# A change to a kernel

A Trainium2 kernel in raw Bass. Each change is traced through the code before it is run; then its result is given, and at the end why.

## The inputs

From the reference program:

~~~python
kernel_name = 'mk_perceiver_d1_seqx_r4_f44c73'
~~~

The reference program's inputs, by name, type and shape:

~~~text
x: float32 [16, 64, 512]
ctx_512: float32 [16, 1601, 128]
L0_xattn_Wq: float32 [512, 512]
L0_xattn_Wkv_expand: float32 [1024, 128]
L0_xattn_Wout: float32 [512, 512]
L0_attn_q_a_w: float32 [192, 512]
L0_attn_q_a_ln_w: float32 [192]
L0_attn_q_b_w: float32 [5120, 192]
L0_attn_kv_a_w: float32 [192, 512]
L0_attn_kv_a_ln_w: float32 [128]
L0_attn_kv_b_w: float32 [5120, 128]
L0_attn_o_w: float32 [512, 1280]
L0_ffn_gate_w: float32 [64, 512]
L0_ffn_gate_up_proj: float32 [64, 512, 384]
L0_ffn_down_proj: float32 [64, 192, 512]
L0_ffn_shared_gate_w: float32 [384, 512]
L0_ffn_shared_up_w: float32 [384, 512]
L0_ffn_shared_down_w: float32 [512, 384]
~~~

## The kernel

This version passes the check below. Parts that the changes do not touch are left out, as marked.

~~~python
from contextlib import ExitStack
import numpy as np
import concourse.bass as bass
from concourse import mybir
B, SQ, D = 16, 64, 512
TOK = B * SQ
P = 128
NT = TOK // P
KD = D // P
XH, XD, XL = 16, 32, 128
MH, DN, DR, DV = 20, 192, 64, 64
QR, KL = 192, 128
E, TOPK, CAP, FI = 64, 6, 128, 192
SI = 2 * FI
H3 = FI // 3
R = 4
# ... lines 17 to 19 left out
C_ID, C_MASK, C_BEFORE, C_IOTA, C_ONES = 0, 128, 256, 384, 512
C_COS, C_SIN, C_TOK = 640, 704, 768
C_SPARE, C_EPS5, C_EPS6, C_HEAD, C_COLS = 776, 777, 778, 779, 784
# ... lines 23 to 50 left out
        for lag, kind in ((1, "R"), (2, "T"), (3, "A")):
# ... lines 52 to 54 left out
def job(t, *names):
    return [("job", n, t) for n in names]
def keys(t, *groups):
    return [("K", ("A", g), t) for g in groups]
def second_and_next(t, cross=True, start=True):
    b = [(("B", k), t) for k in range(MH // 4)]
    a = [(("A", k), t + 1) for k in range(XH // 4)]
    if cross:
        units = [a[0], a[1], b[0], b[1], a[2], b[2], a[3], b[3], b[4]]
        between = {0: job(t, "r0", "l0"), 1: job(t, "l1", "v2_0") + keys(t + 1, 2), 2: job(t, "r1"), 3: job(t, "l2") + keys(t + 1, 3),
                   4: job(t, "r2"), 5: job(t, "l3"), 6: job(t, "l4"), 7: job(t, "v2_1"), 8: job(t, "v2_2")}
        if start:
# ... lines 67 to 76 stand in the diff
    o += attend(units, between)
    del o[o.index(("R",) + b[4]) + 1:]
    if start:
        o += job(t + 2, "xT", "v")
    o += [("T",) + b[3], ("A",) + (a[3] if cross else b[2])]
    o += [("T",) + b[4]] if cross else job(t, "d2") + [("T",) + b[4]]
    if cross:
        o += job(t + 1, "o")
    o += [("A",) + b[3], ("A",) + b[4]]
# ... lines 86 to 105 stand in the diff
    o += attend([(("A", k), 0) for k in range(XH // 4)],
                {1: keys(0, 2), 2: [("ctx", "ctx", 1)] + keys(0, 3) + job(0, "M0"), 3: job(0, "M1"), 4: job(0, "M2"), 5: job(0, "M3")})
    o += job(0, "M4", "M5", "M6", "M7")
    o += job(1, "xT", "v") + job(0, "o") + [("stat", "ln2", 0), ("norm", "ln2", 0)] + job(0, "x2T", "M8")
    return o + job(1, "k") + keys(1, 0, 1) + job(0, "a") + job(1, "q") + job(0, "M9")
O2_BEGIN = 6
# ... lines 112 to 118 stand in the diff
NJOBS, NUNITS = len(NTH["job"]), len(NTH["S"])
assert PER_LOOP["job"] % 2 == 0 and PER_LOOP["S"] % 6 == 0
def nth(kind, name, i, t):
    if type(i) is int:
# ... lines 123 to 126 left out
def build(nc, x, ctxT, consts, wqT, wkvT, woutT, waT, lnq, lnkv, wqb, wqrT, wkb, wvbT, woT,
          gateT, gate_up, down, sgT, suT, sdT, out):
    fp32, u32 = mybir.dt.float32, mybir.dt.uint32
    ALU, ACT, AX = mybir.AluOpType, mybir.ActivationFunctionType, mybir.AxisListType
    hold = ExitStack()
    with hold:
        x3n_rows = nc.dram_tensor("x3n_rows", [ROWS, D], fp32).ap()
# ... lines 134 to 136 left out
        cst = sb("cst", [P, C_COLS])
        x_all = sb("x_all", [P, NT, D])
        x3nT = sb("x3nT", [P, KD, TOK])
        small = sb("small", [P, 64])
        ARENA = 43700
        arena = sb("arena", [P, ARENA])
        used = [0]
        def take(*shape):
            n = int(np.prod(shape))
            v = arena[:, used[0]:used[0] + n]
            used[0] += n
            assert used[0] <= ARENA, used
            if len(shape) == 2:
                v = v.rearrange("p (a b) -> p a b", b=shape[1])
            elif len(shape) == 3:
                v = v.rearrange("p (a b c) -> p a b c", b=shape[1], c=shape[2])
            return v
# ... lines 154 to 159 left out
        dead_at_last_tile = used[0]
# ... lines 161 to 166 left out
        hid_first = take(SI // P, 512)
# ... lines 168 to 171 left out
        used[0] = mark
        WoT, v2, qr, c2T, ql = take(MH // 2, D), take(MH * DV), take(MH // 2, P), take(MH // 2, P), take(MH, P)
        qc0, qc1, klT = take(P), take(P), take(P)
        assert used[0] <= end_attention
        used[0] = 0
        WgT, WsgT, WsuT = take(KD, E), take(KD, SI), take(KD, SI)
        assert used[0] <= dead_at_last_two
# ... lines 179 to 198 stand in the diff
        scratch = take(NT * TOPK, E)
        used[0] = mark + NT * TOPK * P
        odd_sums = arena[:, used[0]:used[0] + NT * D].rearrange("p (a b) -> p a b", b=D)
        pair = take(NT * TOPK, 2, E)
# ... lines 203 to 210 left out
        mx8, sum8, rsum8 = small[:, 32:40], small[:, 40:48], small[:, 48:56]
        ident, mask = cst[:, C_ID:C_ID + P], cst[:, C_MASK:C_MASK + P]
# ... lines 213 to 215 left out
        job_bank, s_bank, t_bank, a_bank = (bank_pair(n) for n in ("job_bank", "s_bank", "t_bank", "a_bank"))
        PER = {}
        def sem(name, per=0):
            s = hold.enter_context(nc.semaphore(name))
            PER[name] = per
            return s, name
# ... lines 222 to 231 left out
        loaded = {n: sem(f"loaded_{n}") for n in (
# ... lines 233 to 235 left out
        copied = [sem(f"copied{k}") for k in range(2)]
# ... lines 237 to 244 left out
        av_ready, av_copied = sem("av_ready"), sem("av_copied")
        dve_chain = sem("dve_chain")
        rows_stored = sem("rows_stored")
        rows_gone = sem("rows_gone")
        zeros_stored = sem("zeros_stored")
        def bank_of(i, name, t):
            return job_bank[nth("job", name, i, t) % 2]
        def jobs(i, n):
            return n // 2 + 1 if type(i) is int else i * (PER_LOOP["job"] // 2) + (n // 2 + 1)
        def wait_filled(eng, i, name, t):
            n = nth("job", name, i, t)
            eng.wait_ge(filled[n % 2][0], jobs(i, n))
        def wait_copied(eng, i, *names, free_for=None):
            latest = {}
            if free_for is not None:
                n = nth("job", free_for[0], i, free_for[1]) - 2
                latest[n % 2] = n
            for name, t in names:
                n = nth("job", name, i, t)
                latest[n % 2] = max(n, latest.get(n % 2, n))
            for slot, n in sorted(latest.items()):
                if n >= 0:
                    eng.wait_ge(copied[slot][0], jobs(i, n))
        JOBS_IN = [(NJOBS + 1) // 2, NJOBS // 2]
# ... lines 269 to 272 left out
        def all_steps(eng, do):
            for kind, name, t in FIRST:
                do(0, kind, name, t)
            with eng.Fori(0, REPEATS) as i:
                for kind, name, t in LOOP:
# ... lines 278 to 293 stand in the diff
        gx_loaded = [sem(f"gx_loaded{r}", 16) for r in range(R)]
        gx_turned, gxT_copied = sem("gx_turned", R), sem("gxT_copied", R)
        gu_filled, silu_done, hid_ready = sem("gu_filled", R), sem("silu_done", R), sem("hid_ready", R)
        rows_copied = sem("rows_copied")
        eo_filled, eo_ready = sem("eo_filled", R), sem("eo_ready", R)
        added = [sem(f"added{k}", 8 * R) for k in range(2)]
        even_loaded = [sem(f"even_loaded{h}") for h in range(2)]
        odd_loaded = [sem(f"odd_loaded{t}") for t in range(NT)]
        out_ready = sem("out_ready")
        out_stored = sem("out_stored")
        block = hold.enter_context(nc.Block())
        @block.sync
        def _(sp):
            sp.sem_inc(rows_gone[0], 1)
            xt = x.rearrange("(t p) d -> p t d", p=P)
            sp.dma_start(cst[:], consts).then_inc(loaded["consts"][0], 16)
            sp.dma_start(x_all[:, 0], xt[:, 0]).then_inc(loaded["x0"][0], 16)
            sp.dma_start(ctxT_all[:, 0:2 * P], ctxT[:, 0:2 * P]).then_inc(loaded["ctx0"][0], 16)
            sp.dma_start(WkvT, wkvT).then_inc(loaded["wkv"][0], 16)
            sp.dma_start(WqT, wqT.rearrange("(k p) n -> p k n", p=P)).then_inc(loaded["wq"][0], 16)
            sp.dma_start(x_all[:, 1], xt[:, 1]).then_inc(loaded["x1"][0], 16)
            for c in range(2):
                h = slice(c * MH // 2, (c + 1) * MH // 2)
                for dst, src in ((wqb0[:, h], wqb[0:P, h]), (wkb0[:, h], wkb[0:P, h]),
                                 (wqb1[0:DN - P, h], wqb[P:DN, h]), (wkb1[0:DN - P, h], wkb[P:DN, h])):
                    sp.dma_start(dst, src).then_inc(loaded[f"qkb{c}"][0], 16)
            for name, dst, src in (
# ... lines 321 to 324 left out
                    ("x2", x_all[:, 2:NT], xt[:, 2:NT]), ("ctx2", ctxT_all[:, 2 * P:], ctxT[:, 2 * P:])):
                sp.dma_start(dst, src).then_inc(loaded[name][0], 16)
            wait_filled(sp, 0, "M9", 0)
            sp.dma_start(WoT, woT.rearrange("(k p) n -> p k n", p=P)).then_inc(loaded["wo"][0], 16)
# ... lines 329 to 334 stand in the diff
                    rows = x3n_rows[tokens(i, t), :]
                    sp.dma_start(rows, xn3).then_inc(rows_stored[0], 16)
                    sp.wait_ge(rows_stored[0], 16 * (t + 1) if type(i) is int else i * 32 + 16 * (t + 1))
                    sp.sem_inc(rows_gone[0], 1)
                if type(i) is int and (kind, t) == ("job", NT - 2):
                    if name == "aT":
                        wait_filled(sp, 0, "q", NT - 1)
                        wait_filled(sp, 0, "k", NT - 1)
                        sp.dma_start(WsgT, sgT.rearrange("(k p) n -> p k n", p=P)).then_inc(loaded["sg"][0], 16)
                        sp.dma_start(WsuT, suT.rearrange("(k p) n -> p k n", p=P)).then_inc(loaded["su"][0], 16)
                        sp.dma_start(WgT, gateT.rearrange("(k p) n -> p k n", p=P)).then_inc(loaded["gate"][0], 16)
# ... lines 346 to 368 stand in the diff
                for r in range(R):
                    sp.wait_ge(eo_filled[0], i * R + (r + 1 - R))
                    load_expert(i, r)
            sp.wait_ge(added[0][0], 16 * E // 2)
            for h in range(2):
                half = slice(h * NT // 2, (h + 1) * NT // 2)
                sp.dma_start(x_all[:, half], sums[0][h * TOK // 2:(h + 1) * TOK // 2].rearrange("(t p) d -> p t d", p=P)
                             ).then_inc(even_loaded[h][0], 16)
            sp.wait_ge(added[1][0], 16 * E // 2)
            for t in range(NT):
                sp.dma_start(odd_sums[:, t], sums[1][t * P:(t + 1) * P]).then_inc(odd_loaded[t][0], 16)
            for t in range(NT):
                sp.wait_ge(out_ready[0], t + 1)
                sp.dma_start(out[t * P:(t + 1) * P], x_all[:, t]).then_inc(out_stored[0], 16)
            sp.wait_ge(out_stored[0], 16 * NT)
        @block.gpsimd
        def _(pool):
# ... lines 386 to 389 left out
            pool.wait_ge(loaded["consts"][0], 16)
            pool.wait_ge(loaded["ctx0"][0], 16)
            def step(i, kind, name, t):
                if kind == "ctx":
                    if t + (type(i) is not int) > 0:
                        wait_filled(pool, i, "k", t - 1)
                        if type(i) is not int:
                            pool.wait_ge(loaded["ctx2"][0], 16)
                            stand()
                    nc.gpsimd.tensor_copy(ctx_cur, ctxT_all[:, tokens(i, t)]).then_inc(ctx_ready[0], 1)
                elif kind == "K":
# ... lines 401 to 407 left out
                    nc.gpsimd.tensor_tensor(
                        kz[:, hg % 2], kT[:, hg].unsqueeze(1).to_broadcast([P, 4, P]),
                        cst[:, C_HEAD:C_HEAD + 4].unsqueeze(2).to_broadcast([P, 4, P]), ALU.mult).then_inc(kz_ready[0], 1)
                elif kind == "R":
                    n = nth("S", name, i, t)
                    wait_unit(pool, rden_ready, name, i, t)
# ... lines 414 to 429 stand in the diff
                stand()
            def gather(i, r, n):
                pool.wait_ge(gx_turned[0], i * R + (r + 1 - R))
                rows_in_place(gather_rows[:, r:r + 1], i * R + r, n)
# ... lines 434 to 436 left out
            def add(i, r, n):
                pool.wait_ge(eo_ready[0], at(eo_ready, i, r + 1))
                rows_in_place(add_rows[:, r:r + 1], i * R + r, n)
                nc.gpsimd.indirect_dma_start(
                    sums[r % 2], bass.IndirectOffsetOnAxis(add_rows[:, r:r + 1], 0), eo[:, r], None,
                    compute_op=ALU.add).then_inc(added[r % 2][0], 16)
            pool.wait_ge(rows_known[0], 1)
# ... lines 444 to 462 left out
        def _(act):
            act.wait_ge(loaded["consts"][0], 16)
            def step(i, kind, name, t):
                def to(dst, src=None):
                    wait_filled(act, i, name, t)
                    n = nth("job", name, i, t)
                    return nc.scalar.copy(dst, job_bank[n % 2][:, :] if src is None else src).then_inc(copied[n % 2][0], 1)
# ... lines 470 to 483 left out
                elif kind == "A":
# ... lines 485 to 490 left out
                    last.then_inc(av_copied[0], 1)
                elif kind == "job":
                    if name[0] == "M":
                        n, m = nth("job", name, i, t), int(name[1])
                        bank = job_bank[n % 2][:, :].rearrange("p (a b c) -> p a b c", a=2, c=P)
                        wait_filled(act, i, name, t)
                        nc.scalar.copy(M0[:, 2 * m:2 * m + 2], bank[:, 0])
                        nc.scalar.copy(M1[0:QR - P, 2 * m:2 * m + 2], bank[0:QR - P, 1]).then_inc(copied[n % 2][0], 1)
# ... lines 499 to 502 left out
                    elif name == "a":
                        bank = bank_of(i, name, t)
                        wait_filled(act, i, name, t)
                        nc.scalar.activation(junk[:, 0:QR], bank[:, 0:QR], ACT.Square, accum_out=ss[:, 0:1])
                        nc.scalar.activation(junk[:, QR:QR + KL], bank[:, QR:QR + KL], ACT.Square, accum_out=ss[:, 1:2]).then_inc(rms_sum[0], 1)
# ... lines 508 to 517 stand in the diff
                    elif name[0] == "r":
                        m = int(name[1])
                        w = min(4, MH // 2 - 4 * m)
                        to(flat(qr[:, 4 * m:4 * m + w]), bank_of(i, name, t)[:, 0:w * P])
                    elif name[0] == "l" and int(name[1]) % 2 == 0:
                        m = int(name[1])
# ... lines 524 to 543 stand in the diff
                if type(i) is not int or i * R + r >= 2:
                    act.wait_ge(gu_filled[0], i * R + (r - 1))
                nc.scalar.copy(gxT[:, r % 2], t_bank[r % 2][:, :]).then_inc(gxT_copied[0], 1)
            def experts(i):
                for r in range(R):
# ... lines 549 to 553 left out
                    nc.scalar.activation(silu_e[0:H3, r % 2], s_bank[r % 2][0:H3, 0:3 * P], ACT.Silu).then_inc(silu_done[0], 1)
            act.wait_ge(table_turned[0], 1)
# ... lines 556 to 561 left out
        def _(dve):
            for n in ("consts", "x0"):
                dve.wait_ge(loaded[n][0], 16)
# ... lines 565 to 570 left out
            def step(i, kind, name, t):
                in_loop = type(i) is not int
                def chained(ins):
                    links[0] += 1
                    ins.then_inc(dve_chain[0], 1)
                    dve.wait_ge(dve_chain[0], i * LINKS_PER_LOOP + links[0] if in_loop else links[0])
# ... lines 577 to 580 left out
                def to(dst, src=None):
                    wait_filled(dve, i, name, t)
                    n = nth("job", name, i, t)
                    nc.vector.tensor_copy(dst, job_bank[n % 2][:, :] if src is None else src).then_inc(copied[n % 2][0], 1)
# ... lines 585 to 593 left out
                elif kind == "norm":
# ... lines 595 to 598 left out
                    dst = {"ln1": xn1, "ln2": xn2, "ln3": xn3}[name]
                    nc.vector.tensor_scalar(dst, residual(i, t), mv[name][:, 0:1], rstd[name],
                                            ALU.subtract, ALU.mult).then_inc(ln_done[name][0], 1)
                elif kind == "S":
# ... lines 603 to 610 left out
                    nc.vector.tensor_scalar(nmx[:, n % 3], mx[:, n % 3], -scale_of[name[0]], None, ALU.mult).then_inc(masked_ready[0], 1)
                elif kind == "R":
                    n = nth("S", name, i, t)
                    wait_unit(dve, exp_done, name, i, t)
                    nc.vector.reciprocal(rden[:, n % 3], den[:, n % 3]).then_inc(rden_ready[0], 1)
                elif kind == "T":
# ... lines 617 to 619 left out
                    nc.vector.tensor_copy(flat(probsT[:, n % 2]), t_bank[n % 2][:, :]).then_inc(pT_copied[0], 1)
                elif kind == "job":
                    bank, slot = bank_of(i, name, t), nth("job", name, i, t) % 2
# ... lines 623 to 627 left out
                        to(flat(xnT))
                    elif name == "q":
                        to(flat(qT))
                    elif name[0] == "l" and int(name[1]) % 2 == 1:
# ... lines 632 to 641 stand in the diff
                        nc.vector.tensor_tensor(x_all[:, m], x_all[:, m], bank[:, :], ALU.add).then_inc(copied[slot][0], 1)
                    elif name in ("o", "o2"):
                        wait_filled(dve, i, name, t)
                        nc.vector.tensor_tensor(residual(i, t), residual(i, t), bank[:, :], ALU.add).then_inc(copied[slot][0], 1)
                    elif name == "a":
# ... lines 647 to 657 left out
                        nc.vector.tensor_scalar(an[:, QR:QR + KL], bank[:, QR:QR + KL], rrms[:, 1:2], None, ALU.mult).then_inc(copied[slot][0], 1)
                    elif name == "aT":
                        wait_filled(dve, i, name, t)
                        nc.vector.tensor_scalar(qc0, bank[:, 0:P], lnq0, None, ALU.mult)
                        nc.vector.tensor_scalar(qc1[0:QR - P], bank[0:QR - P, P:2 * P], lnq1[0:QR - P], None, ALU.mult)
# ... lines 663 to 668 stand in the diff
                step(0, kind, name, t)
            assert links[0] == FIRST_LINKS
            for n in ("lnq0", "lnq1", "lnkv", "x2"):
                dve.wait_ge(loaded[n][0], 16)
            dve.wait_ge(zeros_ready[0], 2)
            with dve.Fori(0, REPEATS) as i:
                for kind, name, t in LOOP:
                    step(i, kind, name, t)
# ... lines 677 to 743 stand in the diff
                g = silu_e[0:H3, r % 2].rearrange("p (m t) -> p m t", t=P)
                u = s_bank[r % 2][H3:2 * H3, 0:3 * P].rearrange("p (m t) -> p m t", t=P)
                nc.vector.tensor_tensor(hid_e[0:H3, r % 2].rearrange("p (m t) -> p m t", t=P), g[:, 0:3:2], u[:, 0:3:2], ALU.mult)
                nc.vector.tensor_tensor(hid_e[H3:2 * H3, r % 2, 0:P], g[:, 1], u[:, 1], ALU.mult).then_inc(hid_ready[0], 1)
            def output(i, r):
# ... lines 749 to 753 left out
                nc.vector.tensor_scalar(eo[:, r], job_bank[r % 2][:, :], w, None, ALU.mult).then_inc(eo_ready[0], 1)
# ... lines 755 to 763 left out
            for t in range(NT):
                dve.wait_ge(even_loaded[t // (NT // 2)][0], 16)
                dve.wait_ge(odd_loaded[t][0], 16)
                nc.vector.tensor_tensor(x_all[:, t], x_all[:, t], odd_sums[:, t], ALU.add).then_inc(out_ready[0], 1)
        @block.tensor
        def _(pe):
            mm = nc.tensor.matmul
            met = set()
            def loads(*names):
                for n in names:
                    if n not in met:
                        met.add(n)
                        pe.wait_ge(loaded[n][0], 16 * (4 if n[:3] == "qkb" else 1))
            def job(i, name, t):
                n = nth("job", name, i, t)
                bank, slot = job_bank[n % 2], n % 2
                def ready(*names):
                    wait_copied(pe, i, *((m, t) for m in names), free_for=(name, t))
# ... lines 782 to 812 left out
                elif name == "o":
                    loads("wout")
                    ready()
                    wait_unit(pe, av_copied, ("A", XH // 4 - 1), i, t)
# ... lines 817 to 838 left out
                elif name[0] == "l":
                    ready("aT")
                    for j in range(4):
                        h, o = 4 * int(name[1]) + j, bank[:, j * P:(j + 1) * P]
                        mm(o, M0[:, h], qc0, start=True, stop=False)
                        last = mm(o, M1[0:QR - P, h], qc1[0:QR - P], start=False, stop=True)
                elif name == "o2":
# ... lines 846 to 865 stand in the diff
                    job(i, name, t)
                elif kind == "begin":
                    pe.wait_ge(loaded["wo"][0], 16)
                    wait_copied(pe, i, free_for=("o2", t))
                    wait_unit(pe, av_copied, ("B", MH // 4 - 2), i, t)
                    for k in range(O2_BEGIN):
                        mm(bank_of(i, "o2", t)[:, :], c2T[:, k], WoT[:, k], start=k == 0, stop=False)
                elif kind == "S":
# ... lines 874 to 881 left out
                    else:
                        if hg == 0:
                            wait_copied(pe, i, ("q", t))
                        pe.wait_ge(kz_ready[0], t * 4 + hg + 1 if type(i) is int else i * 8 + (t * 4 + hg + 1))
# ... lines 886 to 894 left out
                elif kind == "A":
                    n, (which, hg) = nth("S", name, i, t), name
                    wait_unit(pe, pT_copied, name, i, t)
                    wait_unit(pe, av_copied, name, i, t, behind=2)
# ... lines 899 to 902 left out
                    for j in range(4):
                        h = 4 * hg + j
                        if which == "B":
                            o = a_bank[n % 2][DV * (j % 2):DV * (j % 2) + DV, j // 2 * P:j // 2 * P + P]
                            last = mm(o, v2[:, h * DV:(h + 1) * DV], probsT[:, n % 2, j], start=True, stop=True)
                        else:
# ... lines 909 to 914 stand in the diff
            for n in ("wvb", "qr0", "qr1"):
                pe.wait_ge(loaded[n][0], 16)
            with pe.Fori(0, REPEATS) as i:
                for kind, name, t in LOOP:
# ... lines 919 to 960 stand in the diff
                if type(i) is not int or i * R + r >= 2:
                    pe.wait_ge(gxT_copied[0], i * R + (r - 1))
                for k in range(KD):
                    last = nc.tensor.transpose(t_bank[r % 2][:, k * P:(k + 1) * P], gx[:, r, k * P:(k + 1) * P], ident)
                last.then_inc(gx_turned[0], 1)
            def gate_and_up(i, r):
                pe.wait_ge(w_loaded[r][0], at(w_loaded[r], i, 64))
# ... lines 968 to 976 left out
            def down_product(i, r):
# ... lines 978 to 983 left out
                mm(job_bank[r % 2][:, :], hid_e[0:H3, r % 2, P:2 * P], wd1[0:H3, r], start=False, stop=True).then_inc(eo_filled[0], 1)
            def experts(i):
                for r in range(R):
                    if type(i) is not int or i * R + r + 1 < E:
                        turn(i, r + 1)
# ... lines 989 to 994 stand in the diff
            with pe.Fori(1, E // R - 1) as i:
                experts(i)
            experts(E // R - 1)
# ... lines 998 to 1026 left out
~~~

## The check

Each version is built for the chip and then run in the instruction-level simulator with its race detector on. The run must end, and the outputs must be finite and agree with the reference within bounds. A version can fail by a data race, a semaphore race, a deadlock, NaN or inf, wrong values, a read of memory that it has not written, or a refusal by the build. The simulator fills memory that was never written with NaN and refuses most reads of bytes that still belong to an earlier tile.

## Change 1, to the kernel above

~~~diff
--- before.py
+++ after.py
@@ -67,10 +67,10 @@
             between[4] = between[4] + [("stat", "ln1", t + 2)]
             between[5] = [("norm", "ln1", t + 2)] + between[5]
         else:
-            between[5] = between[5] + job(t, "g0", "g1", "g2")
+            between[5] = between[5] + job(t, "g00", "g01", "g02")
     else:
         units = b
-        between = {0: job(t, "l1", "v2_0"), 1: job(t, "r1", "l2"), 2: job(t, "r2", "l3", "v2_1"), 3: job(t, "l4", "d1"), 4: job(t, "v2_2")}
+        between = {0: job(t, "l1", "v2_0", "gl0"), 1: job(t, "r1", "l2"), 2: job(t, "r2", "l3", "v2_1", "gt0") + [("exps", 0, t)], 3: job(t, "l4", "d1"), 4: job(t, "v2_2")}
     o = job(t, "aT") + (job(t, "d0", "r0", "l0") if not cross else [])
     if start:
         o.append(("ctx", "ctx", t + 2))
@@ -86,20 +86,26 @@
     if cross:
         o += [("stat", "ln2", t + 1), ("norm", "ln2", t + 1)]
         if not start:
-            o += job(t, "u0")
+            o += job(t, "u00")
+    else:
+        o.append(("top", 0, t))
     o.append(("begin", "o2", t))
     if cross:
         o += job(t + 1, "x2T")
     o += job(t, "o2") + [("stat", "ln3", t)]
-    o += job(t + 2, "k") + keys(t + 2, 0, 1) if start else job(t, "u1" if cross else "d3")
+    o += job(t + 2, "k") + keys(t + 2, 0, 1) if start else job(t, "u01" if cross else "d3")
     if cross:
         o += job(t + 1, "a")
     o.append(("norm", "ln3", t))
     if start:
         o += job(t + 2, "q")
     elif cross:
-        o += job(t, "u2")
+        o += job(t, "u02")
     return o + job(t, "x3T")
+def last_steps(t):
+    o = job(t, "gl1", "g10", "gt1") + [("exps", 1, t)] + job(t, "g11", "g12") + [("top", 1, t)] + job(t, "u10", "u11")
+    o += [("rank", None, t)] + job(t, "u12", "d4") + [("slots", k, t) for k in range(NT)] + [("turn", None, t)]
+    return o + job(t, "d5", "d6", "d7")
 def first_steps():
     o = [("stat", "ln1", 0), ("norm", "ln1", 0), ("ctx", "ctx", 0)] + job(0, "v", "k") + keys(0, 0, 1) + job(0, "xT", "q")
     o += [("stat", "ln1", 1), ("norm", "ln1", 1)]
@@ -112,7 +118,7 @@
 REPEATS = 3
 FIRST = first_steps()
 LOOP = second_and_next(0) + second_and_next(1)
-LAST = second_and_next(6, start=False) + second_and_next(7, cross=False, start=False)
+LAST = second_and_next(6, start=False) + second_and_next(7, cross=False, start=False) + last_steps(7)
 ALL = FIRST + [(k, n, t + 2 * i) for i in range(REPEATS) for k, n, t in LOOP] + LAST
 NTH = {kind: {(n, t): c for c, (n, t) in enumerate((n, t) for k, n, t in ALL if k == kind)} for kind in ("job", "S")}
 PER_LOOP = {kind: sum(k == kind for k, _, _ in LOOP) for kind in ("job", "S")}
@@ -179,20 +185,20 @@
         used[0] = dead_at_last_two
         WsdT = take(SI // P, D)
         assert used[0] <= dead_at_last_two + KD * D
-        hid_second, silu_s = take(SI // P, 512), take(2, 512)
+        lgT, lg, ex = take(TOK), take(NT, E), take(NT, E)
+        top_w, top_i, top_f = take(NT, 8), take(NT, 8).bitcast(u32), take(NT, 8)
+        choice, chosen_by = take(NT * TOPK, E), take(NT, E)
+        hid_second = take(SI // P, 512)
         assert used[0] <= dead_at_last_tile
+        used[0] = dead_at_last_tile
         wgu, wd0, wd1 = take(R, KD, 2 * FI), take(R, D), take(R, D)
-        choice_at = used[0]
         gx, gxT, eo = take(R, D), take(2, D), take(R, D)
-        choice = arena[:, choice_at:choice_at + NT * TOPK * E].rearrange("p (a b) -> p a b", b=E)
         silu_e, hid_e = take(2, 3 * P), take(2, 2 * P)
         idx_w = take(2, E)
         spare = take(E)
         gather_rows, add_rows = take(R).bitcast(u32), take(R).bitcast(u32)
         row_of = take(E).bitcast(u32)
-        lgT, lg, ex = take(TOK), take(NT, E), take(NT, E)
-        top_w, top_i, top_f = take(NT, 8), take(NT, 8).bitcast(u32), take(NT, 8)
-        chosen_by, before, rank_of = take(NT, E), take(NT, E), take(NT * TOPK)
+        before, rank_of = take(NT, E), take(NT * TOPK)
         mark = used[0]
         hot = take(NT * TOPK, P)
         used[0] = mark
@@ -278,16 +284,11 @@
                     do(i, kind, name, t)
             for kind, name, t in LAST:
                 do(0, kind, name, t)
-        gate_filled, gate_copied = sem("gate_filled"), sem("gate_copied")
-        logits_ready = sem("logits_ready")
-        lg_shifted, lg_exp = sem("lg_shifted"), sem("lg_exp")
-        up_filled, up_silu, up_done = sem("up_filled"), sem("up_silu"), sem("up_done")
-        down_filled, down_added = sem("down_filled"), sem("down_added")
+        lg_exp, choice_ready = sem("lg_exp"), sem("choice_ready")
         before_ready, pos_filled = sem("before_ready"), sem("pos_filled")
-        choice_ready, pair_ready, hot_ready = sem("choice_ready"), sem("pair_ready"), sem("hot_ready")
+        pair_ready, hot_ready = sem("pair_ready"), sem("hot_ready")
         table_filled, table_copied, table_turned = sem("table_filled"), sem("table_copied"), sem("table_turned")
         rows_known = sem("rows_known")
-        route_chain = sem("route_chain")
         pool_chain = sem("pool_chain")
         sums_stored = sem("sums_stored")
         w_loaded = [sem(f"w_loaded{r}", 64) for r in range(R)]
@@ -329,6 +330,13 @@
             sp.wait_ge(zeros_ready[0], 2)
             for rows in (x3n_rows[TOK:ROWS], sums[0][TOK:ROWS], *(sums[1][k * P:(k + 1) * P] for k in range(ROWS // P))):
                 sp.dma_start(rows, zeros).then_inc(zeros_stored[0], 16)
+            def load_expert(i, r):
+                e = i * R + r
+                sp.dma_start(wgu[:, r], gate_up[bass.ds(e, 1)].rearrange("o (k p) n -> p (o k) n", p=P)).then_inc(w_loaded[r][0], 16)
+                rows = down[bass.ds(e, 1)].rearrange("o (f m) n -> m (o f) n", m=3)
+                for m in range(3):
+                    dst = wd1[0:H3, r] if m == 2 else wd0[m * H3:(m + 1) * H3, r]
+                    sp.dma_start(dst, rows[m]).then_inc(w_loaded[r][0], 16)
             def step(i, kind, name, t):
                 if (kind, name) == ("norm", "ln3"):
                     sp.wait_ge(ln_done["ln3"][0], tiles(i, t))
@@ -346,23 +354,13 @@
                     elif name == "o2":
                         wait_filled(sp, 0, "o", NT - 1)
                         sp.dma_start(WsdT, sdT.rearrange("(k p) n -> p k n", p=P)).then_inc(loaded["sd"][0], 16)
+                if (kind, name) == ("job", "x3T") and type(i) is int and t == NT - 1:
+                    wait_copied(sp, 0, ("o2", t), ("x3T", t))
+                    for r in range(R):
+                        load_expert(0, r)
             all_steps(sp, step)
-            for k in range(2):
-                sp.wait_ge(copied[k][0], JOBS_IN[k])
-            def load_expert(i, r):
-                e = i * R + r
-                sp.dma_start(wgu[:, r], gate_up[bass.ds(e, 1)].rearrange("o (k p) n -> p (o k) n", p=P)).then_inc(w_loaded[r][0], 16)
-                rows = down[bass.ds(e, 1)].rearrange("o (f m) n -> m (o f) n", m=3)
-                for m in range(3):
-                    dst = wd1[0:H3, r] if m == 2 else wd0[m * H3:(m + 1) * H3, r]
-                    sp.dma_start(dst, rows[m]).then_inc(w_loaded[r][0], 16)
-            for r in range(R):
-                load_expert(0, r)
             for h in range(2):
-                if h == 0:
-                    wait_copied(sp, 0, *((f"d{m}", NT - 1) for m in range(NT // 2)))
-                else:
-                    sp.wait_ge(down_added[0], NT // 2)
+                wait_copied(sp, 0, *((f"d{m}", NT - 1) for m in range(h * NT // 2, (h + 1) * NT // 2)))
                 sp.dma_start(sums[0][h * TOK // 2:(h + 1) * TOK // 2].rearrange("(t p) d -> p t d", p=P),
                              x_all[:, h * NT // 2:(h + 1) * NT // 2]).then_inc(sums_stored[0], 16)
             with sp.Fori(1, E // R) as i:
@@ -414,16 +412,17 @@
                     nc.gpsimd.tensor_tensor(
                         probs[:, n % 3], probs[:, n % 3], rden[:, n % 3, :].unsqueeze(2).to_broadcast([P, 4, P]),
                         ALU.mult).then_inc(norm_done[0], 1)
+                elif type(i) is int and (kind, name, t) in (("job", "x3T", NT - 1), ("top", 1, NT - 1)):
+                    half = int(kind == "top")
+                    if half == 0:
+                        wait_copied(pool, 0, ("o2", t), ("x3T", t))
+                    pool.wait_ge(choice_ready[0], half + 1)
+                    for k in range(half * NT // 2, (half + 1) * NT // 2):
+                        of = slice(k * TOPK, (k + 1) * TOPK)
+                        nc.gpsimd.tensor_scalar(pair[:, of, 0], choice[:, of], cst[:, C_TOK + k:C_TOK + k + 1], None, ALU.mult)
+                        nc.gpsimd.tensor_tensor(pair[:, of, 1], choice[:, of], top_w[:, k, 0:TOPK].unsqueeze(2).to_broadcast([P, TOPK, E]),
+                                                ALU.mult).then_inc(pair_ready[0], 1)
             all_steps(pool, step)
-            pool.wait_ge(choice_ready[0], 1)
-            for t in range(NT):
-                nc.gpsimd.tensor_scalar(
-                    pair[:, t * TOPK:(t + 1) * TOPK, 0], choice[:, t * TOPK:(t + 1) * TOPK],
-                    cst[:, C_TOK + t:C_TOK + t + 1], None, ALU.mult)
-                last = nc.gpsimd.tensor_tensor(
-                    pair[:, t * TOPK:(t + 1) * TOPK, 1], choice[:, t * TOPK:(t + 1) * TOPK],
-                    top_w[:, t, 0:TOPK].unsqueeze(2).to_broadcast([P, TOPK, E]), ALU.mult)
-            last.then_inc(pair_ready[0], 1)
             def rows_in_place(dst, e, n):
                 nc.gpsimd.tensor_copy(dst, row_of[:, bass.ds(e, 1)]).then_inc(rows_copied[0], 1)
                 pool.wait_ge(rows_copied[0], n + 1)
@@ -508,10 +507,14 @@
                         act.wait_ge(rms_sum[0], tiles(i, t))
                         nc.scalar.activation(rms[:, 0:1], ss[:, 0:1], ACT.Sqrt, bias=eps6, scale=1.0 / QR)
                         nc.scalar.activation(rms[:, 1:2], ss[:, 1:2], ACT.Sqrt, bias=eps6, scale=1.0 / KL).then_inc(rms_std[0], 1)
-                    elif name[0] == "g":
+                    elif name[0:2] == "gl":
+                        h = int(name[2])
+                        to(lgT[0:E, h * 512:(h + 1) * 512], bank_of(i, name, t)[0:E, :])
+                    elif name[0] == "g" and name[1] != "t":
                         wait_filled(act, i, name, t)
                         n = nth("job", name, i, t)
-                        nc.scalar.activation(hid_first[:, int(name[1])], job_bank[n % 2][:, :], ACT.Silu).then_inc(copied[n % 2][0], 1)
+                        hid = (hid_first, hid_second)[int(name[1])]
+                        nc.scalar.activation(hid[:, int(name[2])], job_bank[n % 2][:, :], ACT.Silu).then_inc(copied[n % 2][0], 1)
                     elif name in ("v2_0", "v2_1"):
                         m = int(name[3])
                         to(v2[:, m * 512:(m + 1) * 512])
@@ -524,20 +527,14 @@
                         to(flat(ql[:, 4 * m:4 * m + 4]))
                     elif name == "x3T":
                         to(x3nT[:, :, tokens(i, t)], bank_of(i, name, t)[:, :].rearrange("p (k t) -> p k t", t=P))
+                elif kind == "exps":
+                    of = slice(name * NT // 2, (name + 1) * NT // 2)
+                    wait_copied(act, i, (f"gt{name}", t))
+                    nc.scalar.activation(ex[:, of], lg[:, of], ACT.Exp).then_inc(lg_exp[0], 1)
+                elif kind == "turn":
+                    act.wait_ge(table_filled[0], 1)
+                    nc.scalar.copy(silu_e[:, 0, 0:P], a_bank[1][:, 0:P]).then_inc(table_copied[0], 1)
             all_steps(act, step)
-            for n in range(2):
-                act.wait_ge(gate_filled[0], n + 1)
-                nc.scalar.copy(lgT[0:E, n * 512:(n + 1) * 512], job_bank[n][0:E, :]).then_inc(gate_copied[0], 1)
-            for n in range(SI // P):
-                act.wait_ge(up_filled[0], n + 1)
-                if n >= 2:
-                    act.wait_ge(up_done[0], n - 1)
-                nc.scalar.activation(silu_s[:, n % 2], [s_bank, t_bank][n % 2][0][:, :], ACT.Silu).then_inc(up_silu[0], 1)
-                if n == 0:
-                    act.wait_ge(lg_shifted[0], 1)
-                    nc.scalar.activation(ex, lg, ACT.Exp).then_inc(lg_exp[0], 1)
-            act.wait_ge(table_filled[0], 1)
-            nc.scalar.copy(silu_e[:, 0, 0:P], a_bank[1][:, 0:P]).then_inc(table_copied[0], 1)
             def turned(i, r):
                 i, r = i + r // R, r % R
                 act.wait_ge(gx_turned[0], at(gx_turned, i, r + 1))
@@ -632,10 +629,18 @@
                         m = int(name[1])
                         to(flat(ql[:, 4 * m:4 * m + 4]))
                     elif name[0] == "u":
-                        m = int(name[1])
-                        wait_copied(dve, i, (f"g{m}", t))
+                        hid, m = (hid_first, hid_second)[int(name[1])], int(name[2])
+                        wait_copied(dve, i, (f"g{name[1:]}", t))
                         wait_filled(dve, i, name, t)
-                        nc.vector.tensor_tensor(hid_first[:, m], hid_first[:, m], bank[:, :], ALU.mult).then_inc(copied[slot][0], 1)
+                        nc.vector.tensor_tensor(hid[:, m], hid[:, m], bank[:, :], ALU.mult).then_inc(copied[slot][0], 1)
+                    elif name[0:2] == "gt":
+                        h = int(name[2])
+                        of = slice(h * NT // 2, (h + 1) * NT // 2)
+                        logits = bank[:, 0:NT // 2 * E].rearrange("p (t e) -> p t e", e=E)
+                        wait_filled(dve, i, name, t)
+                        chained(nc.vector.tensor_reduce(mx8[:, of], logits, AX.X, ALU.max))
+                        nc.vector.tensor_tensor(lg[:, of], logits, mx8[:, of].unsqueeze(2).to_broadcast([P, NT // 2, E]),
+                                                ALU.subtract).then_inc(copied[slot][0], 1)
                     elif name[0] == "d":
                         m = int(name[1])
                         wait_filled(dve, i, name, t)
@@ -663,6 +668,52 @@
                         nc.vector.tensor_scalar(klT, bank[:, 2 * P:3 * P], lnk, None, ALU.mult)
                         nc.vector.tensor_copy(krz[0:DR, 0], bank[0:DR, 3 * P:4 * P])
                         nc.vector.tensor_copy(krz[DR:2 * DR, 1], bank[DR:2 * DR, 3 * P:4 * P]).then_inc(copied[slot][0], 1)
+                elif kind == "top":
+                    half = range(name * NT // 2, (name + 1) * NT // 2)
+                    of = slice(half.start, half.stop)
+                    dve.wait_ge(lg_exp[0], name + 1)
+                    chained(nc.vector.tensor_reduce(sum8[:, of], ex[:, of], AX.X, ALU.add))
+                    chained(nc.vector.reciprocal(rsum8[:, of], sum8[:, of]))
+                    chained(nc.vector.tensor_tensor(lg[:, of], ex[:, of], rsum8[:, of].unsqueeze(2).to_broadcast([P, NT // 2, E]), ALU.mult))
+                    for k in half:
+                        last = nc.vector.max(top_w[:, k], lg[:, k])
+                    chained(last)
+                    for k in half:
+                        last = nc.vector.max_index(top_i[:, k], top_w[:, k], lg[:, k])
+                    chained(last)
+                    chained(nc.vector.tensor_copy(top_f[:, of], top_i[:, of]))
+                    for k in half:
+                        last = nc.vector.tensor_tensor(
+                            choice[:, k * TOPK:(k + 1) * TOPK], cst[:, C_IOTA:C_IOTA + E].unsqueeze(1).to_broadcast([P, TOPK, E]),
+                            top_f[:, k, 0:TOPK].unsqueeze(2).to_broadcast([P, TOPK, E]), ALU.is_equal)
+                    last.then_inc(choice_ready[0], 1)
+                    dve.wait_ge(choice_ready[0], name + 1)
+                    chained(nc.vector.tensor_reduce(chosen_by[:, of], choice[:, half.start * TOPK:half.stop * TOPK].rearrange(
+                        "p (t k) e -> p t e k", k=TOPK), AX.X, ALU.add))
+                    if name == 1:
+                        chained(nc.vector.memset(before[:, 0], 0.0))
+                        for k in range(1, NT):
+                            last = nc.vector.tensor_tensor(before[:, k], before[:, k - 1], chosen_by[:, k - 1], ALU.add)
+                            if k < NT - 1:
+                                chained(last)
+                        last.then_inc(before_ready[0], 1)
+                elif kind == "rank":
+                    dve.wait_ge(pos_filled[0], 1)
+                    for k in range(NT):
+                        last = nc.vector.tensor_tensor(
+                            scratch[:, k * TOPK:(k + 1) * TOPK], choice[:, k * TOPK:(k + 1) * TOPK],
+                            a_bank[0][:, k * E:(k + 1) * E].unsqueeze(1).to_broadcast([P, TOPK, E]), ALU.mult)
+                    chained(last)
+                    chained(nc.vector.tensor_reduce(rank_of, scratch, AX.X, ALU.add))
+                elif kind == "slots":
+                    for n in range(name * TOPK, (name + 1) * TOPK):
+                        last = nc.vector.tensor_scalar(hot[:, n], cst[:, C_IOTA:C_IOTA + P], rank_of[:, n:n + 1], None, ALU.is_equal)
+                    last.then_inc(hot_ready[0], 1)
+                elif kind == "turn":
+                    dve.wait_ge(table_turned[0], 1)
+                    chained(nc.vector.tensor_copy(idx_w.rearrange("p a b -> p (a b)"), a_bank[1][:, P:2 * P]))
+                    chained(nc.vector.tensor_scalar(spare, idx_w[:, 0], 0.0, cst[:, C_SPARE:C_SPARE + 1], ALU.is_equal, ALU.mult))
+                    nc.vector.scalar_tensor_tensor(row_of, idx_w[:, 0], -1.0, spare, ALU.add, ALU.add).then_inc(rows_known[0], 1)
             for kind, name, t in FIRST:
                 if (kind, name, t) == ("stat", "ln1", 1):
                     dve.wait_ge(loaded["x1"][0], 16)
@@ -677,67 +728,6 @@
             links[0] = FIRST_LINKS + REPEATS * LINKS_PER_LOOP
             for kind, name, t in LAST:
                 step(0, kind, name, t)
-            count = [0]
-            def link(ins):
-                count[0] += 1
-                ins.then_inc(route_chain[0], 1)
-                dve.wait_ge(route_chain[0], count[0])
-            def bc8(v8):
-                return v8.unsqueeze(2).to_broadcast([P, NT, E])
-            def shared_product(n):
-                dve.wait_ge(up_silu[0], n + 1)
-                nc.vector.tensor_tensor(hid_second[:, n], silu_s[:, n % 2],
-                                        [s_bank, t_bank][n % 2][1][:, :], ALU.mult).then_inc(up_done[0], 1)
-            dve.wait_ge(logits_ready[0], 1)
-            logits = a_bank[0][:, :].rearrange("p (t e) -> p t e", e=E)
-            link(nc.vector.tensor_reduce(mx8, logits, AX.X, ALU.max))
-            nc.vector.tensor_tensor(lg, logits, bc8(mx8), ALU.subtract).then_inc(lg_shifted[0], 1)
-            shared_product(0)
-            dve.wait_ge(lg_exp[0], 1)
-            link(nc.vector.tensor_reduce(sum8, ex, AX.X, ALU.add))
-            link(nc.vector.reciprocal(rsum8, sum8))
-            link(nc.vector.tensor_tensor(lg, ex, bc8(rsum8), ALU.mult))
-            for t in range(NT):
-                last = nc.vector.max(top_w[:, t], lg[:, t])
-            link(last)
-            shared_product(1)
-            for t in range(NT):
-                last = nc.vector.max_index(top_i[:, t], top_w[:, t], lg[:, t])
-            link(last)
-            link(nc.vector.tensor_copy(top_f, top_i))
-            for t in range(NT):
-                last = nc.vector.tensor_tensor(
-                    choice[:, t * TOPK:(t + 1) * TOPK], cst[:, C_IOTA:C_IOTA + E].unsqueeze(1).to_broadcast([P, TOPK, E]),
-                    top_f[:, t, 0:TOPK].unsqueeze(2).to_broadcast([P, TOPK, E]), ALU.is_equal)
-            last.then_inc(choice_ready[0], 1)
-            dve.wait_ge(choice_ready[0], 1)
-            link(nc.vector.tensor_reduce(chosen_by, choice.rearrange("p (t k) e -> p t e k", k=TOPK), AX.X, ALU.add))
-            shared_product(2)
-            link(nc.vector.memset(before[:, 0], 0.0))
-            for t in range(1, NT):
-                last = nc.vector.tensor_tensor(before[:, t], before[:, t - 1], chosen_by[:, t - 1], ALU.add)
-                if t < NT - 1:
-                    link(last)
-            last.then_inc(before_ready[0], 1)
-            dve.wait_ge(pos_filled[0], 1)
-            for t in range(NT):
-                last = nc.vector.tensor_tensor(
-                    scratch[:, t * TOPK:(t + 1) * TOPK], choice[:, t * TOPK:(t + 1) * TOPK],
-                    a_bank[0][:, t * E:(t + 1) * E].unsqueeze(1).to_broadcast([P, TOPK, E]), ALU.mult)
-            link(last)
-            link(nc.vector.tensor_reduce(rank_of, scratch, AX.X, ALU.add))
-            for n in range(NT * TOPK):
-                last = nc.vector.tensor_scalar(hot[:, n], cst[:, C_IOTA:C_IOTA + P], rank_of[:, n:n + 1], None, ALU.is_equal)
-                if n % TOPK == TOPK - 1:
-                    last.then_inc(hot_ready[0], 1)
-            for m in range(NT // 2):
-                t = NT // 2 + m
-                dve.wait_ge(down_filled[0], m + 1)
-                nc.vector.tensor_tensor(x_all[:, t], x_all[:, t], [s_bank, t_bank][m % 2][m // 2][:, :], ALU.add).then_inc(down_added[0], 1)
-            dve.wait_ge(table_turned[0], 1)
-            link(nc.vector.tensor_copy(idx_w.rearrange("p a b -> p (a b)"), a_bank[1][:, P:2 * P]))
-            link(nc.vector.tensor_scalar(spare, idx_w[:, 0], 0.0, cst[:, C_SPARE:C_SPARE + 1], ALU.is_equal, ALU.mult))
-            nc.vector.scalar_tensor_tensor(row_of, idx_w[:, 0], -1.0, spare, ALU.add, ALU.add).then_inc(rows_known[0], 1)
             def expert(i, r):
                 dve.wait_ge(silu_done[0], at(silu_done, i, r + 1))
                 dve.wait_ge(eo_filled[0], i * R + max(r - 1, 0) if type(i) is int and i == 0 else i * R + (r - 1))
@@ -846,20 +836,31 @@
                     wait_unit(pe, av_copied, ("B", MH // 4 - 1), i, t)
                     for k in range(O2_BEGIN, MH // 2):
                         last = mm(bank[:, :], c2T[:, k], WoT[:, k], start=False, stop=k == MH // 2 - 1)
+                elif name[0:2] == "gl":
+                    loads("gate")
+                    h = int(name[2])
+                    ready(*(("x3T",) if h == 1 else ()))
+                    for k in range(KD):
+                        last = mm(bank[0:E, :], WgT[:, k], x3nT[:, k, h * 512:(h + 1) * 512], start=k == 0, stop=k == KD - 1)
+                elif name[0:2] == "gt":
+                    h = int(name[2])
+                    ready(f"gl{h}")
+                    for k in range(NT // 2):
+                        last = nc.tensor.transpose(bank[:, k * E:(k + 1) * E], lgT[0:E, h * 512 + k * P:h * 512 + (k + 1) * P], cst[0:E, C_ID:C_ID + E])
                 elif name[0] in "gu":
                     loads("sg", "su")
                     ready()
-                    m, w = int(name[1]), WsgT if name[0] == "g" else WsuT
+                    h, m, w = int(name[1]), int(name[2]), WsgT if name[0] == "g" else WsuT
                     for k in range(KD):
-                        last = mm(bank[:, :], w[:, k, m * P:(m + 1) * P], x3nT[:, k, 0:512], start=k == 0, stop=k == KD - 1)
+                        last = mm(bank[:, :], w[:, k, m * P:(m + 1) * P], x3nT[:, k, h * 512:(h + 1) * 512], start=k == 0, stop=k == KD - 1)
                 elif name[0] == "d":
                     loads("sd")
-                    if name == "d0":
-                        wait_copied(pe, i, *((f"u{m}", NT - 2) for m in range(SI // P)))
+                    h, m = divmod(int(name[1]), NT // 2)
+                    if m == 0:
+                        wait_copied(pe, i, *((f"u{h}{k}", NT - 2 + h) for k in range(SI // P)))
                     ready()
-                    m = int(name[1])
                     for k in range(SI // P):
-                        last = mm(bank[:, :], hid_first[:, k, m * P:(m + 1) * P], WsdT[:, k], start=k == 0, stop=k == SI // P - 1)
+                        last = mm(bank[:, :], (hid_first, hid_second)[h][:, k, m * P:(m + 1) * P], WsdT[:, k], start=k == 0, stop=k == SI // P - 1)
                 last.then_inc(filled[slot][0], 1)
             def step(i, kind, name, t):
                 if kind == "job":
@@ -909,6 +910,21 @@
                             last = mm(a_bank[n % 2][XD * j:XD * (j + 1), 0:P], v[:, t % 2, h * XD:(h + 1) * XD],
                                       probsT[:, n % 2, j], start=True, stop=True)
                     last.then_inc(av_ready[0], 1)
+                elif kind == "rank":
+                    pe.wait_ge(before_ready[0], 1)
+                    pe.wait_ge(av_copied[0], NUNITS)
+                    mm(a_bank[0][:, :], cst[:, C_BEFORE:C_BEFORE + P], chosen_by.rearrange("p t e -> p (t e)"), start=True, stop=False)
+                    mm(a_bank[0][:, :], cst[:, C_ONES:C_ONES + P], before.rearrange("p t e -> p (t e)"), start=False, stop=True).then_inc(pos_filled[0], 1)
+                elif kind == "slots":
+                    pe.wait_ge(pair_ready[0], name + 1)
+                    pe.wait_ge(hot_ready[0], name + 1)
+                    for n in range(name * TOPK, (name + 1) * TOPK):
+                        last = mm(a_bank[1][:, 0:P], pair[:, n].rearrange("p a e -> p (a e)"), hot[:, n], start=n == 0, stop=n == NT * TOPK - 1)
+                    if name == NT - 1:
+                        last.then_inc(table_filled[0], 1)
+                elif kind == "turn":
+                    pe.wait_ge(table_copied[0], 1)
+                    nc.tensor.transpose(a_bank[1][:, P:2 * P], silu_e[:, 0, 0:P], ident).then_inc(table_turned[0], 1)
             pe.wait_ge(loaded["consts"][0], 16)
             for kind, name, t in FIRST:
                 step(0, kind, name, t)
@@ -919,42 +935,6 @@
                     step(i, kind, name, t)
             for kind, name, t in LAST:
                 step(0, kind, name, t)
-            for k in range(2):
-                pe.wait_ge(copied[k][0], JOBS_IN[k])
-            pe.wait_ge(loaded["gate"][0], 16)
-            for n in range(2):
-                for k in range(KD):
-                    last = mm(job_bank[n][0:E, :], WgT[:, k], x3nT[:, k, n * 512:(n + 1) * 512], start=k == 0, stop=k == KD - 1)
-                last.then_inc(gate_filled[0], 1)
-            pe.wait_ge(gate_copied[0], 2)
-            pe.wait_ge(av_copied[0], NUNITS)
-            for t in range(NT):
-                last = nc.tensor.transpose(a_bank[0][:, t * E:(t + 1) * E], lgT[0:E, t * P:(t + 1) * P], cst[0:E, C_ID:C_ID + E])
-            last.then_inc(logits_ready[0], 1)
-            for n in range(SI // P):
-                if n >= 2:
-                    pe.wait_ge(up_done[0], n - 1)
-                for b, w in enumerate((WsgT, WsuT)):
-                    for k in range(KD):
-                        last = mm([s_bank, t_bank][n % 2][b][:, :], w[:, k, n * P:(n + 1) * P],
-                                  x3nT[:, k, 512:TOK], start=k == 0, stop=k == KD - 1)
-                last.then_inc(up_filled[0], 1)
-            pe.wait_ge(before_ready[0], 1)
-            mm(a_bank[0][:, :], cst[:, C_BEFORE:C_BEFORE + P], chosen_by.rearrange("p t e -> p (t e)"), start=True, stop=False)
-            mm(a_bank[0][:, :], cst[:, C_ONES:C_ONES + P], before.rearrange("p t e -> p (t e)"), start=False, stop=True).then_inc(pos_filled[0], 1)
-            pe.wait_ge(up_done[0], SI // P)
-            for m in range(NT // 2):
-                for k in range(SI // P):
-                    last = mm([s_bank, t_bank][m % 2][m // 2][:, :], hid_second[:, k, m * P:(m + 1) * P], WsdT[:, k], start=k == 0, stop=k == SI // P - 1)
-                last.then_inc(down_filled[0], 1)
-            pe.wait_ge(pair_ready[0], 1)
-            for n in range(NT * TOPK):
-                if n % TOPK == 0:
-                    pe.wait_ge(hot_ready[0], n // TOPK + 1)
-                last = mm(a_bank[1][:, 0:P], pair[:, n].rearrange("p a e -> p (a e)"), hot[:, n], start=n == 0, stop=n == NT * TOPK - 1)
-            last.then_inc(table_filled[0], 1)
-            pe.wait_ge(table_copied[0], 1)
-            nc.tensor.transpose(a_bank[1][:, P:2 * P], silu_e[:, 0, 0:P], ident).then_inc(table_turned[0], 1)
             def turn(i, r):
                 i, r = i + r // R, r % R
                 pe.wait_ge(gx_loaded[r][0], at(gx_loaded[r], i, 16))
@@ -989,6 +969,8 @@
                     gate_and_up(i, r)
                     if type(i) is not int or i * R + r > 0:
                         down_product(i, r - 1)
+            for k in range(2):
+                pe.wait_ge(copied[k][0], JOBS_IN[k])
             pe.wait_ge(rows_known[0], 1)
             turn(0, 0)
             experts(0)
~~~

### Trace

**Step 1. Inventory, in diff order.**
- Schedule: `g0..g2`, `u0..u2` become `g00..g02`, `u00..u02`. Tile 7 gains jobs `gl0`, `gt0` and steps `exps 0`, `top 0`. `last_steps(7)` holds the routing and the second half of the shared expert.
- `LAST` grows, so `NJOBS` and `JOBS_IN` grow.
- Arena: `lgT, lg, ex, top_*, choice, chosen_by` move below `dead_at_last_tile`; `silu_s` goes; `wgu` onward starts at `dead_at_last_tile`.
- Semaphores: gate, up, down, logits and `route_chain` go.
- SP: `load_expert(0, r)` is issued at `x3T` of tile 7; `sums` stores wait on `d` jobs.
- Pool: `pair` is built in two halves.
- ACT: `gl` copies, `g1*` Silu, `exps`, `turn`.
- DVE: `gt`, `u1*`, `top`, `rank`, `slots`, `turn`.
- PE: the same steps; the `JOBS_IN` wait moves to just before `rows_known`.

**Step 2. Arena arithmetic.** The low block is `WsdT` 1536, `lgT` 1024, `lg` 512, `ex` 512, three top buffers 192, `choice` 48*64 = 3072, `chosen_by` 512, `hid_second` 1536: 8896 elements. It must fit between `dead_at_last_two` and `dead_at_last_tile`, whose values are left out. The high block is 10240 (weights) + 5120 + 1280 + 128 + 64 + 8 + 64 + 512 + 48 = 17464, then `hot` 6144 and `pair` 6144, giving 29752. With ARENA at 43700, `dead_at_last_tile` may be at most 13948. Neither total can be formed from the printed lines.

**Step 3. Does `lgT` or `WsdT` overwrite something live?** `WsdT` still loads after `wait_filled(sp, 0, "o", NT - 1)`, in its old place. `lgT` is written by ACT only after `gl0` is filled. That job follows all cross-attention work, `o`, `x2T` and `a` of tile 7 and `aT` in PE order, and the Trainium skill (TensorE) says matmuls complete in program order. `lg` and `choice` come later still. Which buffers lie below `dead_at_last_tile` is left out; its name and assertion are all that is printed.

**Step 4. Does `gl` read finished rows?** `gl0` reads columns 0:512, tiles 0 to 3, copied during the loop. `gl1` reads 512:1024 and calls `ready("x3T")` with t = 7. `g10` and `u10` follow in PE order. WgT waits on `loads("gate")`; the others wait on `loads("sg", "su")`. No gap appears.

**Step 5. Logit transposes.** `gt0` calls `ready("gl0")`, then writes 4 blocks of [128, 64] at columns 0:256 of a job bank. DVE waits for filled, reduces into `mx8[:, 0:4]`, is chained, subtracts into `lg[:, 0:4]` and increments copied. One input is PSUM and the other SBUF, so the operands are legal. `gt1` uses lgT columns 512 + k*128 and halves 4:8. `exps` waits for the copy of `gt{name}` before reading `lg`, and `top` waits for `lg_exp >= name + 1` before overwriting `lg`.

**Step 6. Can two producers meet one copied count?** ACT and DVE both increment `copied[slot]`. Job n+2 in a slot is filled only after PE waited for copied of job n through `free_for`, so the increments are ordered. `filled` comes from PE alone. `chained` in LAST uses `links[0]`, reset to FIRST_LINKS + REPEATS * LINKS_PER_LOOP, and continues upward from there.

**Step 7. Top-k halves.** For name = 0, `half` is 0..3; for 1 it is 4..7. Max, max_index, float copy, then `choice` rows 0:24 or 24:48, each link waited. `choice_ready` reaches 1, then 2. `chosen_by` is reduced over that half. `before` is built for k = 1..7 at name 1 only, when both halves are chained; the last link increments `before_ready`, and PE waits for it.

**Step 8. Pool halves.** At `x3T` of tile 7 Pool waits for its copy and `choice_ready >= 1`, writes pairs for k = 0..3 and increments `pair_ready` four times; at `top 1` k = 4..7 bring it to 8. PE `slots` k waits for `pair_ready >= k + 1` and `hot_ready >= k + 1`. `choice` and `top_w` are not rewritten afterwards.

**Step 9. Is `wgu` loaded over live attention buffers or `hid_first`?** The jobs end `o2`, `d3`, `x3T`. `o2` and `x3T` share a slot (n and n+2), so `wait_copied` reduces to the x3T count and d3's copy is not waited for. Is that enough? d3's hid_first reads are PE matmuls ahead of the x3T transposes, complete before x3T is filled; DVE's part of d3 touches only the bank and x_all. `WoT`, `c2T`, `probsT` reads precede as well. SP has itself waited on `rows_stored` for tile 7's xn3. That closes the loads.

**Step 10. Same question for `pair`.** Pool does not wait for `rows_stored`. If xn3 lay under the shifted `pair`, SP's row DMA could still be reading it. The old code had no such wait either, but at different addresses. Where xn3 lies is left out, so this stays a residual risk.

**Step 11. `scratch` against `hot`.** Both start at `mark`. DVE's `chained(tensor_reduce(rank_of, scratch))` finishes before `slots` writes `hot`. The data chain is intact.

**Step 12. Accumulators.** `rank` waits for `av_copied` NUNITS, then fills a_bank[0] in one group. `slots` accumulates 48 matmuls into a_bank[1][:, 0:P] with start only at n = 0; no other matmul enters that bank until the table is copied. The later transpose goes to columns P:2P. d and u jobs use job banks.

**Step 13. Shared expert.** `g1m` Silu goes to `hid_second[:, m]`, `u1m` waits for `g1m` at t = 7 and multiplies. `d4` gives divmod(4, 4) = (1, 0) and waits for u10..u12 at NT - 1; `d0` waits for u00..u02 at NT - 2, where they are scheduled. `d7` reads block m = 3 and adds into x_all[:, 7], after DVE's own `o2` and `norm` of tile 7. The `sums` stores wait for d0..d3 and d4..d7.

**Step 14. Deadlock?** All engines walk one list. `rank` needs `top 1`, earlier; DVE `rank` needs PE's same step, whose earlier jobs need only earlier copies; DVE `u12` follows and `d4` needs it. `turn` needs PE's last `slots`, ACT's copy, PE's transpose, DVE's read: no backward edge.

**Step 15. Handing over to the experts.** PE waits for JOBS_IN on both slots, covering d7, before reusing job banks. s_bank and t_bank were last read in tile 7's attention, which finished before `o2`. `gx` is gathered only after `rows_known`; weights use their own `w_loaded`.

**Step 16. Weighing.** No certain fault was found. The riskiest access is the early load into `wgu`, closed by `wait_copied(sp, 0, ("o2", t), ("x3T", t))` together with PE order. What remains is the unseen arena layout: a size assertion, or an overlap giving a race. The forecast is a pass.

Verdict before the run: it passes the check (chance of passing: 80 in 100).

### Result

The version passed the check.

## Why change 1 passed

A near version failed with a data race:

~~~text
RaceCondition: Single-core race (core 0)
WRITE(x3nT) without proper synchronization with prior op READ(x3nT) which is PE instruction #1997, but this WRITE is only synchronized with PE instructions through #1996.
Prior Instruction I-4272 :  PE Matmult wait:S[copied0]>=95 out=[dt.float32@job_bank0_set:[[512, 64], [1, 512]]] in=[dt.float32@x3nT_set+512:[[4096, 128], [1, 512]], dt.float32@arena_set:[[43700, 128], [1, 64]]] start_tensor_calc=True stop_tensor_calc=False tile_size=(128, 64) tile_position=(0, 0) 
[cut]
~~~

From that version to this one:

~~~diff
--- before.py
+++ after.py
@@ -839,6 +839,6 @@
                 elif name[0:2] == "gl":
                     loads("gate")
-                    ready()
                     h = int(name[2])
+                    ready(*(("x3T",) if h == 1 else ()))
                     for k in range(KD):
                         last = mm(bank[0:E, :], WgT[:, k], x3nT[:, k, h * 512:(h + 1) * 512], start=k == 0, stop=k == KD - 1)
~~~

The easiest place to break is `gl1`, the first job after `x3T` of tile 7. It reads `x3nT[:, k, 512:1024]`, and ACT's copy of `x3T` writes that range's last tile. `x3T` takes the neighbouring job index and therefore the other slot. `free_for` looks only at n - 2, which is `d3`, in `gl1`'s own slot.

The passing line `ready(*(("x3T",) if h == 1 else ()))` adds a wait on the slot that `x3T` increments. The near version had `ready()`. Its message shows this: the matmul writes `job_bank0`, reads `x3nT_set+512` and waits only for `copied0>=95`. By `n // 2 + 1` that is job 188, so `gl1` is 190 and `x3T` 189, counted on the other semaphore. The write is ordered after PE #1996, likely the last transpose of `x3T`, but not against the read in #1997.

`gl0` needs no name: it reads tiles 0 to 3, whose copies later jobs on both slots already waited for. Before this change the gate matmuls sat behind PE's `JOBS_IN` waits on both slots.

The rule is from the code: a wait on one `copied` slot for job n - 2 says nothing of job n - 1's copy on the other. A chip run of the near version is not run; PE and ACT are ordered only by semaphores (skill page), so stale columns are likely.

The trace in hindsight. The forecast was right. Step 4 decided it: `gl1` "calls `ready("x3T")` with t = 7". It closed the place where the near version fails, though without saying that `free_for` alone covers only the other slot. Step 16 ranked the early `wgu` load as riskiest; step 9's reason for that load holds. Steps 2, 3 and 10 rested on left-out arena lines. The passing build settles the size assertions of step 2, and the clean race check settles the `xn3` and `pair` doubt of step 10 for the simulator only.

To carry over. When a block behind a full drain of both slots becomes a job in an alternating two-slot queue, check each job that reads its immediate predecessor's copied output: the slot-free wait covers n - 2 only, so n - 1 must be named unless another wait already covers its copy.
